# A change to a kernel

A Trainium2 kernel in raw Bass. Each change is traced through the code before it is run; then its result is given, and at the end why.

## The inputs

From the reference program:

~~~python
kernel_name = 'mk_cond_resid_d4_seqx_r2_62f061'
~~~

The reference program's inputs, by name, type and shape:

~~~text
x: float32 [2, 2048, 512]
cond_1024: float32 [2, 512]
L0_cond_Wx: float32 [512, 512]
L0_cond_Wh: float32 [512, 512]
L0_cond_b: float32 [512]
L2_cond_W_ih: float32 [512, 512]
L2_cond_W_hh: float32 [512, 512]
L2_cond_b_ih: float32 [512]
L2_cond_b_hh: float32 [512]
L3_cond_Wz: float32 [1024, 512]
L3_cond_bz: float32 [512]
L3_cond_Wr: float32 [1024, 512]
L3_cond_br: float32 [512]
L3_cond_Wh: float32 [1024, 512]
L3_cond_bh: float32 [512]
L3_cond_Wp: float32 [512, 512]
L3_cond_bp: float32 [512]
~~~

## The kernel

This version passes the check below. Parts that the changes do not touch are left out, as marked.

~~~python
import concourse.bass as bass
from concourse import mybir
from contextlib import ExitStack
B, T, D = 2, 2048, 512
P = 128
QUAD = 32
NJ = P // QUAD
KT = D // P
STEPS = QUAD // B
ROWS = STEPS * B
CHUNKS = T // STEPS
PROP = 4
LAG = 2
GROUPS = STEPS // PROP
HALF = STEPS // 2
AHEAD = STEPS * LAG
GATE_PIECES = ((0, PROP), (PROP, HALF), (HALF, STEPS))
KH = KT // 2
W = P // 2
PARTS = 3
SPLIT_OPS = (2 * PARTS - 1) * KT
def cond_resid_kernel(nc, xT, condT, w_rnn_x, w_rnn_h, b_rnn, w_ih, w_hh, b_ih, b_hh,
# ... lines 23 to 27 left out
    with ctx:
        def sb(name, *free, dtype=fp32):
            return ctx.enter_context(nc.sbuf_tensor(name, [P, *free], dtype))[:]
        def sem(name):
            return ctx.enter_context(nc.semaphore(name))
        def piece_sems(name):
            return [sem(name + "_low"), sem(name + "_high")]
        rnn_x = sb("rnn_x", KT, D)
        rnn_h = sb("rnn_h", KT, NJ, P)
        rnn_h_parts = sb("rnn_h_parts", KT, NJ, PARTS, P, dtype=bf16)
        z_h_parts = sb("z_h_parts", KT, NJ, PARTS, P, dtype=bf16)
        ih = sb("ih", KT, D)
        hh = sb("hh", KT, D)
        rcz_x = sb("rcz_x", KT, NJ, 3 * P)
        r_h = sb("r_h", KT, D)
        z_h = sb("z_h", KT, NJ, P)
        c_h = sb("c_h", KT, D)
# ... lines 45 to 51 stand in the diff
        cond = sb("cond", KT, B)
        ones = sb("ones", QUAD)
        x_next = sb("x_next", KT, ROWS)
        x_mid = sb("x_mid", KT, ROWS)
        rnn_hist = sb("rnn_hist", KT, ROWS)
        rnn_rows = sb("rnn_rows", P)
        gates_rows = sb("gates_rows", 3, P)
        rnn_seeds = sb("rnn_seeds", STEPS, P)
        gates_seeds = sb("gates_seeds", STEPS, 3, P)
        x1 = sb("x1", KT, ROWS)
        qx = sb("qx", KT, ROWS)
        qx_half = sb("qx_half", 2, ROWS)
        qx_sum = sb("qx_sum", ROWS)
        logit = sb("logit", ROWS)
        top = sb("top", STEPS)
        shifted = sb("shifted", ROWS)
        expd = sb("expd", ROWS)
        denom = sb("denom", STEPS)
        inv = sb("inv", STEPS)
        weight = sb("weight", ROWS)
# ... lines 72 to 78 stand in the diff
        y = sb("y", KT, ROWS)
        h_term = sb("h_term", KT, B)
        h_term_a = sb("h_term_a", KT, B)
        h_term_T = sb("h_term_T", KT, QUAD)
        l_state, l_pre = sb("l_state", KT, PARTS, B), sb("l_pre", KT, B)
        l_T, z_T = sb("l_T", KT, QUAD), sb("z_T", KT, QUAD)
# ... lines 85 to 91 left out
        def part(h, q, k=slice(0, KT)):
            k0, k1 = (k.start, k.stop) if isinstance(k, slice) else (k, k + 1)
            first = B * SCAN * k0 + SCAN - 1 + q
            words = h[:, first:first + B * SCAN * (k1 - k0) - SCAN + 1:SCAN]
            return words.rearrange("p (k b) -> p k b", b=B) if isinstance(k, slice) else words
# ... lines 97 to 108 left out
        ps_z, ps_l, ps_mid, ps_p = (bank(n) for n in ("ps_z", "ps_l", "ps_mid", "ps_p"))
# ... lines 110 to 113 left out
        p_T = sb("p_T", KT, QUAD)
        logits_at, rnn_in_at = slice(0, ROWS), slice(3 * P, 4 * P)
        loaded_rnn, loaded_ih, loaded_gru = sem("loaded_rnn"), sem("loaded_ih"), sem("loaded_gru")
        x_next_loaded, x_mid_loaded, stored = sem("x_next_loaded"), sem("x_mid_loaded"), sem("stored")
        banks_clear, banks_open, ones_set, states_set = sem("banks_clear"), sem("banks_open"), sem("ones_set"), sem("states_set")
        h_term_product, h_term_T_done = sem("h_term_product"), sem("h_term_T_done")
        h_term_a_done, h_term_ready = sem("h_term_a_done"), sem("h_term_ready")
        l_seeded, l_product, l_T_done, l_pre_done, l_tanh_done = (
            sem(n) for n in ("l_seeded", "l_product", "l_T_done", "l_pre_done", "l_tanh_done"))
        l_state_done, l_rest_done, l_ready = sem("l_state_done"), sem("l_rest_done"), sem("l_ready")
        cond_split, rnn_weight_parts = sem("cond_split"), sem("rnn_weight_parts")
        c_weights_halved = sem("c_weights_halved")
        loaded_z, z_weight_parts = sem("loaded_z"), sem("z_weight_parts")
        h_rest_done, h_parts_ready, z_pre_done = sem("h_rest_done"), sem("h_parts_ready"), sem("z_pre_done")
        r_seeded, r_product = sem("r_seeded"), piece_sems("r_product")
        r_T_done, r_tanh_done = piece_sems("r_T_done"), piece_sems("r_tanh_done")
        z_seeded, z_product, z_T_done, z_tanh_done = (sem(n) for n in ("z_seeded", "z_product", "z_T_done", "z_tanh_done"))
        c_seeded, c_product = sem("c_seeded"), piece_sems("c_product")
        c_T_done = piece_sems("c_T_done")
        c_and_kept_done, c_tanh_high_done = sem("c_and_kept_done"), sem("c_tanh_high_done")
        rh_ready = piece_sems("rh_ready")
        state_ready, h_pre_ready = piece_sems("state_ready"), piece_sems("h_pre_ready")
        p_seeded, p_product, p_T_done = sem("p_seeded"), sem("p_product"), sem("p_T_done")
        x1_done, qx_done, qx_half_done, qx_sum_done = (sem(n) for n in ("x1_done", "qx_done", "qx_half_done", "qx_sum_done"))
# ... lines 138 to 146 stand in the diff
        y_ready, x3_ready = sem("y_ready"), sem("x3_ready")
        def after(engine, semaphore, count):
            if not isinstance(count, int) or count > 0:
                engine.wait_ge(semaphore, count)
        def running(i):
            if not isinstance(i, int):
                return True, True, True, True
            return i < CHUNKS, 1 <= i <= CHUNKS, LAG <= i, i + 2 < CHUNKS
        def next_rnn(i):
            return not isinstance(i, int) or i + 1 < CHUNKS
        def next_gru(i):
            return not isinstance(i, int) or LAG <= i + 1 < CHUNKS + LAG
        def group(i, u):
            return GROUPS * (i - LAG) + u // PROP + 1
        def scanned(i, t, u):
            if u % PROP == PROP - 1:
                return h_pre, h_pre_ready, group(i, u)
            return h_odd if u % 2 else h_even, state_ready, t + AHEAD + 1
        def entering(u):
            return h_even if u % 2 else h_odd
        def rnn_behind(i, u):
            return not isinstance(i, int) or 0 < STEPS * i + u <= STEPS * CHUNKS
        def last_step(i, u):
            return isinstance(i, int) and i == CHUNKS + LAG - 1 and u == STEPS - 1
        def rnn_runs(i, u):
            return not isinstance(i, int) or STEPS * i + u < STEPS * CHUNKS
# ... lines 173 to 182 left out
        def _(sp):
            sp.dma_start(x_next[:, :, :], xT[0, :, :, :]).then_inc(x_next_loaded, 16)
            for tile, dram in ((rnn_x, w_rnn_x), (bias_rnn, b_rnn), (cond, condT), (rnn_h.rearrange("p k j n -> p k (j n)"), w_rnn_h)):
                sp.dma_start(tile, dram).then_inc(loaded_rnn, 16)
            sp.dma_start(x_mid[:, :, :], xT[0, :, :, :]).then_inc(x_mid_loaded, 16)
            for tile, dram in ((hh, w_hh), (bias_ih, b_ih), (bias_hh, b_hh), (ih, w_ih)):
                sp.dma_start(tile, dram).then_inc(loaded_ih, 16)
            def spill_rnn(chunk):
                sp.wait_ge(rnn_rows_done, chunk + 1)
                for half in range(2):
                    after(sp, rnn_fetched[half], 16 * B * chunk)
                sp.dma_start(rnn_spill, rnn_rows[:, :]).then_inc(rnn_spilled, 16)
            def fetch_rnn(chunk, half):
                steps = slice(HALF * half, HALF * (half + 1))
                sp.wait_ge(rnn_spilled, 16 * (chunk + 1))
# ... lines 198 to 201 left out
            def fetch_gates(chunk, piece, gru_step=None):
                first, last = GATE_PIECES[piece]
                steps = slice(first, last)
                if piece == 0:
                    sp.wait_ge(gates_spilled, 16 * (chunk + 1))
                if gru_step is not None:
                    sp.wait_ge(rh_ready[0], gru_step + AHEAD)
                for b in range(B):
                    for gates, row in ((slice(0, 2), b), (slice(2, 3), PARTS * b)):
                        sp.dma_start(gates_seeds[row:P:QUAD, steps, gates, :],
                                     gates_spill.rearrange("(j t b) g n -> j t b g n", j=NJ, b=B)[:, steps, b, gates, :])\
                          .then_inc(gates_fetched[piece], 16)
            sp.wait_ge(rnn_in_product, 1)
            sp.dma_start(x_next[:, :, :], xT[1, :, :, :]).then_inc(x_next_loaded, 16)
            sp.wait_ge(seeds_clear, 3)
# ... lines 217 to 219 left out
            sp.dma_start(z_h.rearrange("p k j n -> p k (j n)"), w_z_h).then_inc(loaded_z, 16)
            for tile, dram in ((rcz_x[:, :, :, 0:2 * P], w_rc_x), (rcz_x[:, :, :, 2 * P:3 * P], w_z_x.rearrange("p k (j n) -> p k j n", j=NJ)), (bias_rcz, b_rcz), (bias_p, b_p), (r_h, w_r_h), (c_h, w_c_h), (prop_w, w_p)):
                sp.dma_start(tile, dram).then_inc(loaded_gru, 16)
            def iteration(i):
                rnn, mid, gru, proj = running(i)
                if proj:
                    sp.wait_ge(rnn_in_product, i + 2)
                    sp.dma_start(x_next[:, :, :], xT[i + 2, :, :, :]).then_inc(x_next_loaded, 16)
                if mid and (not isinstance(i, int) or i < CHUNKS):
                    sp.wait_ge(x1_done, i)
                    sp.dma_start(x_mid[:, :, :], xT[i, :, :, :]).then_inc(x_mid_loaded, 16)
                if next_rnn(i):
                    spill_rnn(i + 1)
                if gru:
                    fetch_gates(i - LAG, 2, STEPS * (i - LAG) + PROP - 1)
                if next_rnn(i):
                    fetch_rnn(i + 1, 0)
                if mid:
                    if gru:
# ... lines 239 to 246 stand in the diff
                if next_rnn(i):
                    fetch_rnn(i + 1, 1)
                if gru:
                    sp.wait_ge(y_ready, STEPS * (i - LAG + 1))
                    sp.dma_start(out[i - LAG, :, :, :], y[:, :, :]).then_inc(stored, 16)
            all_iterations(sp, iteration)
            sp.wait_ge(stored, 16 * CHUNKS)
        @block.gpsimd
        def _(pool):
            tt = nc.gpsimd.tensor_tensor
            nc.gpsimd.memset(ones[:, :], 1.0).then_inc(ones_set, 1)
            nc.gpsimd.memset(rnn_seeds[:, :, :], 0.0).then_inc(seeds_clear, 1)
            nc.gpsimd.memset(gates_seeds[:, :, :, :], 0.0).then_inc(seeds_clear, 1)
            nc.gpsimd.memset(zeros[:, :], 0.0).then_inc(seeds_clear, 1)
            pool.wait_ge(loaded_rnn, 16 * 4)
            pool.wait_ge(loaded_ih, 16 * 4)
            pool.wait_ge(h_term_T_done, 1)
            tt(h_term_a[:, :, :], h_term_T[:, :, 0:B], bias_hh[:, :].unsqueeze(2).to_broadcast([P, KT, B]), ALU.add).then_inc(h_term_a_done, 1)
# ... lines 265 to 270 stand in the diff
                pool.wait_ge(ready[1], count)
                rows = slice(B * u, B * (u + 1))
                tt(y[:, :, rows], x3[:, :, rows], part(h, 0), ALU.add).then_inc(y_ready, 1)
            def split(i, u):
                t = STEPS * i + u
                pool.wait_ge(l_state_done, t + 1)
                tt(l_state[:, :, 1, :], l_state[:, :, 0, :], top_halves(l_state[:, :, 0, :]), ALU.subtract).then_inc(l_rest_done, 1)
# ... lines 278 to 280 left out
                tt(l_state[:, :, 2, :], l_state[:, :, 1, :], top_halves(l_state[:, :, 1, :]), ALU.subtract).then_inc(l_ready, 1)
            def by_step(tile):
                return tile.rearrange("p (t b) -> p t b", b=B)
            def iteration(i):
                rnn, mid, gru, proj = running(i)
                if gru:
                    after(pool, stored, 16 * (i - LAG))
                for u in range(STEPS):
                    if gru and u > 0:
                        output(i, u - 1)
                    if mid and u == 5:
                        pool.wait_ge(expd_done, i)
                        tt(denom[:, :], by_step(expd[:, :])[:, :, 0], by_step(expd[:, :])[:, :, 1], ALU.add).then_inc(denom_done, 1)
                    if rnn_behind(i, u):
                        split(i, u - 1)
                    if mid and u == 0:
                        pool.wait_ge(l_tanh_done, STEPS * i)
                        pool.wait_ge(x_mid_loaded, 16 * i)
                        tt(x1[:, :, :], x_mid[:, :, :], rnn_hist[:, :, :], ALU.add).then_inc(x1_done, 1)
                    if mid and u == 1:
                        pool.wait_ge(x1_done, i)
                        for k in range(KT):
                            last = tt(by_step(qx[:, k, :]), by_step(x1[:, k, :]), cond[:, k, :].unsqueeze(1).to_broadcast([P, STEPS, B]), ALU.mult)
                        last.then_inc(qx_done, 1)
                    if mid and u == 2:
                        pool.wait_ge(qx_done, i)
                        tt(qx_half[:, :, :], qx[:, 0:2, :], qx[:, 2:4, :], ALU.add).then_inc(qx_half_done, 1)
                        pool.wait_ge(qx_half_done, i)
                        tt(qx_sum[:, :], qx_half[:, 0, :], qx_half[:, 1, :], ALU.add).then_inc(qx_sum_done, 1)
                    if mid and u == 4:
                        pool.wait_ge(top_done, i)
                        tt(by_step(shifted[:, :]), by_step(logit[:, :]), top[:, :].unsqueeze(2).to_broadcast([P, STEPS, B]),
                           ALU.subtract).then_inc(shifted_done, 1)
                    if mid and u == 5:
                        pool.wait_ge(inv_done, i)
                        tt(by_step(weight[:, :]), by_step(expd[:, :]), inv[:, :].unsqueeze(2).to_broadcast([P, STEPS, B]),
                           ALU.mult).then_inc(weight_done, 1)
                        pool.wait_ge(weight_done, i)
# ... lines 319 to 330 stand in the diff
                if gru:
                    output(i, STEPS - 1)
                    pool.wait_ge(y_ready, STEPS * (i - LAG + 1))
                if mid:
                    tt(x3[:, :, :], x2[:, :, :], mid_tanh[:, :, :], ALU.add).then_inc(x3_ready, 1)
                    pool.wait_ge(x3_ready, i)
# ... lines 337 to 347 stand in the diff
                    for j in range(NJ):
                        last = nc.tensor.matmul(psum[QUAD * j:QUAD * j + B, 0:P], stationary(k), w[:, k, P * j:P * (j + 1)],
                                                start=False, stop=(k == KT - 1), skip_group_check=True)
                return last
            def product_in_parts(psum, state_parts, w_parts, tiles=range(KT)):
                for k in tiles:
                    for q in range(PARTS):
                        for j in range(NJ):
                            last = nc.tensor.matmul(psum[QUAD * j:QUAD * j + PARTS * B, 0:P], state_parts(k), w_parts[:, k, j, q, :],
                                                    start=False, stop=(k == KT - 1 and q == PARTS - 1), skip_group_check=True)
                return last
            def halved_product(pair, at, stationary, w, ready, count, done, early=((0, 0), (0, 1), (1, 0))):
                def piece(k, n):
                    for j in range(NJ):
                        last = nc.tensor.matmul(pair[QUAD * j:QUAD * j + B, n, at:at + W], stationary(k), w[:, k, P * j + W * n:P * j + W * (n + 1)],
                                                start=False, stop=(k == KT - 1), skip_group_check=True)
                    return last
                pe.wait_ge(ready[0], count)
                for k, n in early:
                    piece(k, n)
                pe.wait_ge(ready[1], count)
                for n in range(2):
                    for k in range(KT):
                        if (k, n) not in early:
                            last = piece(k, n)
                    last.then_inc(done[n], 1)
            def open_bank(psum):
                for j in range(NJ):
                    last = nc.tensor.matmul(psum[QUAD * j:QUAD * (j + 1), 0:P], zeros[:, :], rnn_x[:, 0, 0:P], start=True, stop=True)
# ... lines 377 to 386 stand in the diff
            pe.wait_ge(seeds_clear, 3)
            for psum in (ps_l, ps_z, ps_p, ps_r[:, 0, :], ps_r[:, 1, :], ps_c[:, 0, :], ps_c[:, 1, :]):
                open_bank(psum).then_inc(banks_open, 1)
            project_rnn_input(1)
            pe.wait_ge(loaded_ih, 16 * 4)
            product(ps_mid, B, lambda k: cond[:, k, :], columns(hh)).then_inc(h_term_product, 1)
            pe.wait_ge(states_set, 1)
            pe.wait_ge(ones_set, 1)
            pe.wait_ge(rnn_weight_parts, SPLIT_OPS)
# ... lines 396 to 409 stand in the diff
                if gru:
# ... lines 411 to 416 stand in the diff
                    if not gru:
                        pe.wait_ge(l_seeded, t + 1)
                    after(pe, l_ready, t)
                    state = lambda k: rows_of(top_halves(l_state[:, k, :, :]))
                    product_in_parts(ps_l, state, rnn_h_parts, range(0, 1))
                    if advance is not None:
                        advance()
                    product_in_parts(ps_l, state, rnn_h_parts, range(1, KT)).then_inc(l_product, 1)
                elif advance is not None:
                    advance()
            def propagation(g):
                for n, k in enumerate(PIECES):
                    pe.wait_ge(h_pre_ready[n], g)
                    last = seeded_product(ps_p, lambda k: part(h_pre, 0, k), prop_w, range(k.start, k.stop))
                last.then_inc(p_product, 1)
            for i in range(LAG):
                if i == 1:
                    pe.wait_ge(loaded_gru, 16 * 7)
                for u in range(STEPS):
# ... lines 436 to 440 left out
                    if i > 0 and u == 11:
                        project_gates(i)
                    if u == 15:
                        project_rnn_input(i + 2)
# ... lines 445 to 457 stand in the diff
                pe.reg_add(even, even, 2)
                pe.reg_add(odd, odd, 2)
            def pair_of_steps(rnn):
                step(rnn, True, even, 0)
                step(rnn, True, odd, 1, two_steps_on)
            def next_group():
# ... lines 464 to 470 stand in the diff
                    return "chunks_" + name + "_" + part
                def arm(part):
                    return nc.body(label(part), valid_engines=[pe.engine])
                pe.addr_align(256, offset=0, max_nops=0)
                pe.br(label("pair"))
                with arm("pair"):
                    pair_of_steps(rnn)
                    pe.br_lt(even, stop, on_true=label("pair"), on_false=label("group"))
                with arm("group"):
                    propagation(groups)
                    pe.br_lt(even, after_mid, on_true=label("early"), on_false=label("late"))
                with arm("early"):
                    pe.br_lt(even, after_logits, on_true=label("logits"), on_false=label("mid"))
                with arm("logits"):
                    softmax_logits(chunk)
                    next_group()
                    pe.br(label("pair"))
                with arm("mid"):
                    project_mid(chunk)
                    next_group()
                    pe.br(label("pair"))
                with arm("late"):
                    pe.br_lt(even, after_gates, on_true=label("gates"), on_false=label("last"))
                with arm("gates"):
                    project_gates(chunk)
                    next_group()
# ... lines 497 to 503 stand in the diff
                nc.switch_bb(label("done"))
            def last_chunk():
                pe.br("tail_pair")
                with nc.body("tail_pair", valid_engines=[pe.engine]):
                    pair_of_steps(False)
                    pe.br_lt(even, stop, on_true="tail_pair", on_false="tail_group")
                with nc.body("tail_group", valid_engines=[pe.engine]):
                    propagation(groups)
                    next_group()
                    pe.br_lt(even, STEPS * (CHUNKS + LAG) - PROP, on_true="tail_pair", on_false="tail_end")
# ... lines 514 to 521 left out
        def _(dve):
            tt = nc.vector.tensor_tensor
            for psum in (ps_r[:, 0, :], ps_r[:, 1, :], ps_z, ps_c[:, 0, :], ps_c[:, 1, :], ps_l, ps_mid, ps_p):
                last = nc.vector.memset(psum[:, :], 0.0)
            last.then_inc(banks_clear, 1)
# ... lines 527 to 530 left out
            for n, k in enumerate(((0, KH), (KH, KT))):
                nc.vector.memset(rh[:, k[0]:k[1], :], 0.0).then_inc(rh_ready[n], AHEAD - 1)
            for h in (h_even, h_odd):
                last = nc.vector.memset(part(h, 2), 0.0)
            last.then_inc(h_parts_ready, AHEAD - 1)
            dve.wait_ge(banks_clear, 4)
            def transposed(tile, psum):
                return nc.vector.transpose(tile, psum[:, 0:P])
            def transpose_piece(n, product, pair, at, pieces, T_done, count):
                dve.wait_ge(product[n], count)
                nc.vector.transpose(pieces[n].rearrange("p k r -> p (k r)"), pair[:, n, at:at + W]).then_inc(T_done[n], 1)
            def flat(tile):
                return tile.rearrange("p k r -> p (k r)")
            def rnn_input_rows(chunk):
                dve.wait_ge(rnn_in_product, chunk + 1)
                after(dve, rnn_spilled, 16 * chunk)
                tt(rnn_rows[:, :], ps_mid[:, rnn_in_at], bias_rnn[:, :], ALU.add).then_inc(rnn_rows_done, 1)
            dve.wait_ge(loaded_rnn, 16 * 4)
            rnn_input_rows(0)
            for n, k in enumerate(PIECES):
                nc.vector.tensor_copy(part(h_odd, 0, k), cond[:, k, :]).then_inc(state_ready[n], AHEAD)
            nc.vector.tensor_copy(l_state[:, :, 0, :], cond[:, :, :]).then_inc(cond_split, 1)
            dve.wait_ge(cond_split, 1)
            tt(l_state[:, :, 1, :], l_state[:, :, 0, :], top_halves(l_state[:, :, 0, :]), ALU.subtract).then_inc(cond_split, 1)
            dve.wait_ge(cond_split, 2)
            tt(l_state[:, :, 2, :], l_state[:, :, 1, :], top_halves(l_state[:, :, 1, :]), ALU.subtract).then_inc(states_set, 1)
            def split_weights(w, w_parts, done, ops):
                for n in ops:
# ... lines 559 to 562 left out
                    else:
                        tt(w[:, k, :, :], w[:, k, :, :], w_parts[:, k, :, stage // 2, :], ALU.subtract).then_inc(done, 1)
            split_weights(rnn_h, rnn_h_parts, rnn_weight_parts, range(SPLIT_OPS))
            dve.wait_ge(h_term_product, 1)
            transposed(flat(h_term_T[:, :, :]), ps_mid).then_inc(h_term_T_done, 1)
            rnn_input_rows(1)
            dve.wait_ge(states_set, 1)
            def rnn_T(i, u):
                dve.wait_ge(l_product, STEPS * i + u + 1)
                transposed(flat(l_T[:, :, :]), ps_l).then_inc(l_T_done, 1)
# ... lines 573 to 577 left out
            def split_state(i, u):
                t = STEPS * (i - LAG) + u
                h = entering(u)
                dve.wait_ge(state_ready[1], t + AHEAD)
                after(dve, y_ready, t - 1)
                tt(part(h, 1), part(h, 0), part_top(h, 0), ALU.subtract).then_inc(h_rest_done, 1)
# ... lines 584 to 586 left out
                tt(part(h, 2), part(h, 1), part_top(h, 1), ALU.subtract).then_inc(h_parts_ready, 1)
            def iteration(i):
                rnn, mid, gru, proj = running(i)
                for u in range(STEPS):
                    t = STEPS * (i - LAG) + u
# ... lines 592 to 596 left out
                    if gru:
# ... lines 598 to 600 left out
                        transpose_piece(1, r_product, ps_r, R_AT, r_T, r_T_done, t + 1)
                        for n, k in enumerate(PIECES):
                            dve.wait_ge(r_tanh_done[n], t + 1)
                            nc.vector.scalar_tensor_tensor(rh[:, k, :], r_tanh[:, k, :], 1.0, part(entering(u), 0, k), ALU.add, ALU.mult).then_inc(rh_ready[n], 1)
                        dve.wait_ge(z_product, t + 1)
# ... lines 606 to 628 stand in the diff
                    if mid and u == 5:
                        dve.wait_ge(denom_done, i)
                        nc.vector.reciprocal(inv[:, :], denom[:, :]).then_inc(inv_done, 1)
                    if gru:
                        transpose_piece(0, c_product, ps_c, C_AT, c_T, c_T_done, t + 1)
                        dve.wait_ge(z_tanh_done, t + 1)
                        nc.vector.scalar_tensor_tensor(scan_add[:, :, :, 1], z_tanh[:, :, :], 1.0, part(entering(u), 0), ALU.add, ALU.mult).then_inc(c_and_kept_done, 1)
                        transpose_piece(1, c_product, ps_c, C_AT, c_T, c_T_done, t + 1)
                        h, ready, _ = scanned(i, t, u)
                        for n, k in enumerate(PIECES):
# ... lines 639 to 642 left out
                            nc.vector.tensor_tensor_scan(scan_row(h, k),
                                                         scan_mul[:, k, :, :].rearrange("p k b s -> p (k b s)"),
                                                         scan_add[:, k, :, :].rearrange("p k b s -> p (k b s)"),
                                                         0.0, ALU.mult, ALU.add).then_inc(ready[n], 1)
                    if u % PROP == PROP - 1 and gru and not last_step(i, u):
                        dve.wait_ge(p_product, group(i, u))
                        transposed(flat(p_T[:, :, :]), ps_p).then_inc(p_T_done, 1)
                    if isinstance(i, int) and i == LAG - 1:
                        if u < 10:
# ... lines 652 to 657 stand in the diff
        def _(act):
            def seed(psum, rows):
                return nc.scalar.activation(psum[:, 0:P], rows, ACT.Copy)
            def seed_pair(pair, at, rows):
                return nc.scalar.activation(pair[:, :, at:at + W], rows.rearrange("p (h n) -> p h n", h=2), ACT.Copy)
            def seed_rnn(i, u):
                if u % HALF == 0:
# ... lines 665 to 677 stand in the diff
                if u < STEPS - 1:
                    seed_gate(i, u + 1, gate, psum, T_done, seeded)
                elif next_gru(i):
                    seed_gate(i + 1, 0, gate, psum, T_done, seeded)
            def rnn_state(i, u):
                act.wait_ge(l_pre_done, STEPS * i + u + 1)
                nc.scalar.activation(l_state[:, :, 0, :], l_pre[:, :, :], ACT.Tanh).then_inc(l_state_done, 1)
            def rnn_tanh(i, u):
                if u == 0 and not (isinstance(i, int) and i == 0):
                    act.wait_ge(x1_done, i)
                nc.scalar.activation(rnn_hist[:, :, B * (u % STEPS):B * (u % STEPS + 1)], l_pre[:, :, :], ACT.Tanh).then_inc(l_tanh_done, 1)
            act.wait_ge(banks_open, 7)
            act.wait_ge(states_set, 1)
            def iteration(i):
                rnn, mid, gru, proj = running(i)
                for u in range(STEPS):
                    t = STEPS * (i - LAG) + u
                    if rnn_behind(i, u) and not gru:
                        rnn_state(i, u - 1)
# ... lines 697 to 705 stand in the diff
                            nc.scalar.activation(r_tanh[:, k, :], r_T[n][:, :, 0:B], ACT.Tanh, scale=0.5).then_inc(r_tanh_done[n], 1)
                            if rnn_behind(i, u):
                                if n == 0:
                                    rnn_state(i, u - 1)
                                else:
                                    rnn_tanh(i, u - 1)
                        if rnn:
# ... lines 713 to 719 stand in the diff
                        nc.scalar.activation(scan_mul[:, :, :, 1], z_tanh[:, :, :], ACT.Copy, bias=1.0, scale=-1.0)
# ... lines 721 to 726 stand in the diff
                        act.wait_ge(shifted_done, i)
                        nc.scalar.activation(expd[:, :], shifted[:, :], ACT.Exp).then_inc(expd_done, 1)
                    if u % PROP == PROP - 1:
                        if gru and not last_step(i, u):
                            for n, k in enumerate(PIECES):
                                if n == 0:
                                    act.wait_ge(p_T_done, group(i, u))
                                nc.scalar.activation(part(h_odd, 0, k), p_T[:, k, 0:B], ACT.Tanh).then_inc(state_ready[n], 1)
                            seed(ps_p, bias_p[:, :]).then_inc(p_seeded, 1)
                            seed_next_gate(i, u, 1, ps_c, c_T_done[1], c_seeded)
                if isinstance(i, int) and i == LAG - 1:
                    act.wait_ge(loaded_gru, 16 * 7)
# ... lines 739 to 745 stand in the diff
    import concourse.bacc as bacc
    from concourse.bass_utils import run_bass_kernel_spmd
    a = {k: np.asarray(v) for k, v in inputs.items()}
    def by_feature(w):
        rest = w.shape[1:]
        w = w.reshape(NJ, KT, QUAD, *rest)
        return np.ascontiguousarray(np.swapaxes(w, 1, 2).reshape(P, KT, *rest))
    def by_row(b):
        return np.ascontiguousarray(np.repeat(b.reshape(NJ, P), QUAD, axis=0))
    Wr, Wz, Wh = a["L3_cond_Wr"], a["L3_cond_Wz"], a["L3_cond_Wh"]
    rc = np.stack([Wr[:D].reshape(D, NJ, P), Wh[:D].reshape(D, NJ, P)], axis=2).reshape(D, NJ, 2 * P)
    x = a["x"].reshape(B, CHUNKS, STEPS, NJ, KT, QUAD).transpose(1, 3, 5, 4, 2, 0)
    x = np.ascontiguousarray(x.reshape(CHUNKS, P, KT, ROWS))
    arrays = {
# ... lines 760 to 763 left out
        "w_rc_x": by_feature(rc), "w_z_x": by_feature(Wz[:D]),
        "w_r_h": by_feature(Wr[D:]), "w_z_h": by_feature(Wz[D:]), "w_c_h": by_feature(Wh[D:]),
# ... lines 766 to 777 left out
~~~

## The check

Each version is built for the chip and then run in the instruction-level simulator with its race detector on. The run must end, and the outputs must be finite and agree with the reference within bounds. A version can fail by a data race, a semaphore race, a deadlock, NaN or inf, wrong values, a read of memory that it has not written, or a refusal by the build. The simulator fills memory that was never written with NaN and refuses most reads of bytes that still belong to an earlier tile. The race detector takes semaphore waits and drains, with what follows from them, as order. Queue order serves between TensorE's matmuls and transposes, except in the row-tile case below; on another engine it does not order a compute instruction's write after an earlier compute instruction's read, whatever the distance. It also counts as data races, when nothing orders them, two engines on one PSUM bank and 32-partition quadrant, reads included; two matmuls from different row tiles of one tiling mode into one bank and quadrant; and two Pool instructions in which different Q7 cores both read or both write the same 16 partitions, the cores being counted from each operand's start partition. A wait on an engine's compute instruction covers its earlier compute instructions. Most reads of SBUF or PSUM bytes last written under another tensor's name are refused, padding included.

## Change 1, to the kernel above

~~~diff
--- before.py
+++ after.py
@@ -45,7 +45,9 @@
         prop_w = sb("prop_w", KT, D)
         bias_ih = sb("bias_ih", KT)
         bias_hh = sb("bias_hh", KT)
-        bias_rnn = sb("bias_rnn", P)
+        mid_seeds = sb("mid_seeds", 2, P)
+        h_rows, bias_rnn = mid_seeds[:, 0, :], mid_seeds[:, 1, :]
+        h_rep = sb("h_rep", KT, ROWS)
         bias_rcz = sb("bias_rcz", 3, P)
         bias_p = sb("bias_p", P)
         zeros = sb("zeros", QUAD)
@@ -72,7 +74,6 @@
         weight1 = sb("weight1", ROWS)
         x2 = sb("x2", KT, ROWS)
         mid_T = sb("mid_T", KT, ROWS)
-        mid_pre = sb("mid_pre", KT, ROWS)
         mid_tanh = sb("mid_tanh", KT, ROWS)
         x3_new = sb("x3_new", KT, ROWS)
         x3 = sb("x3", KT, ROWS)
@@ -138,9 +139,11 @@
         logit_product, logit_done, top_done, shifted_done = (sem(n) for n in ("logit_product", "logit_done", "top_done", "shifted_done"))
         expd_done, denom_done, inv_done, weight_done = (sem(n) for n in ("expd_done", "denom_done", "inv_done", "weight_done"))
         weight1_done, x2_done, mid_product, mid_T_done = (sem(n) for n in ("weight1_done", "x2_done", "mid_product", "mid_T_done"))
-        mid_pre_done, mid_tanh_done, x3_new_done, gates_in_product = (sem(n) for n in ("mid_pre_done", "mid_tanh_done", "x3_new_done", "gates_in_product"))
-        rc_rows_done, z_rows_done = sem("rc_rows_done"), sem("z_rows_done")
+        mid_tanh_done, x3_new_done, gates_in_product = (sem(n) for n in ("mid_tanh_done", "x3_new_done", "gates_in_product"))
+        gates_rows_done = sem("gates_rows_done")
         rnn_in_product, rnn_rows_done = sem("rnn_in_product"), sem("rnn_rows_done")
+        mid_seeded, gates_in_seeded = sem("mid_seeded"), sem("gates_in_seeded")
+        h_rep_ready, h_rows_done = sem("h_rep_ready"), sem("h_rows_done")
         rnn_spilled, gates_spilled, seeds_clear = sem("rnn_spilled"), sem("gates_spilled"), sem("seeds_clear")
         rnn_fetched = [sem("rnn_fetched_0"), sem("rnn_fetched_1")]
         gates_fetched = [sem("gates_fetched_%d" % first) for first, _ in GATE_PIECES]
@@ -239,8 +242,7 @@
                         sp.wait_ge(rh_ready[0], STEPS * i + PROP)
                     for piece in range(3):
                         after(sp, gates_fetched[piece], 16 * 2 * B * (i - 1))
-                    sp.wait_ge(rc_rows_done, i)
-                    sp.wait_ge(z_rows_done, i)
+                    sp.wait_ge(gates_rows_done, i)
                     sp.dma_start(gates_spill, gates_rows[:, :, :]).then_inc(gates_spilled, 16)
                     fetch_gates(i - 1, 0)
                     fetch_gates(i - 1, 1, STEPS * (i - LAG) + STEPS - 1 if gru else None)
@@ -265,6 +267,10 @@
             pool.wait_ge(h_term_a_done, 1)
             tt(h_term[:, :, :], h_term_a[:, :, :], bias_ih[:, :].unsqueeze(2).to_broadcast([P, KT, B]), ALU.add).then_inc(h_term_ready, 1)
             pool.wait_ge(h_term_ready, 1)
+            for k in range(KT):
+                last = tt(h_rep[:, k, :].rearrange("p (t b) -> p t b", b=B), zeros[:, :].rearrange("p (t b) -> p t b", b=B),
+                          h_term[:, k, :].unsqueeze(1).to_broadcast([P, STEPS, B]), ALU.add)
+            last.then_inc(h_rep_ready, 1)
             def output(i, u):
                 t = STEPS * (i - LAG) + u
                 h, ready, count = scanned(i, t, u)
@@ -319,12 +325,6 @@
                         tt(weight1[:, :], weight[:, :], ones[:, :], ALU.add).then_inc(weight1_done, 1)
                         pool.wait_ge(weight1_done, i)
                         tt(x2[:, :, :], x1[:, :, :], weight1[:, :].unsqueeze(1).to_broadcast([P, KT, ROWS]), ALU.mult).then_inc(x2_done, 1)
-                    if mid and u == 8:
-                        pool.wait_ge(mid_T_done, i)
-                        for k in range(KT):
-                            last = tt(by_step(mid_pre[:, k, :]), by_step(mid_T[:, k, :]),
-                                      h_term[:, k, :].unsqueeze(1).to_broadcast([P, STEPS, B]), ALU.add)
-                        last.then_inc(mid_pre_done, 1)
                     if mid and u == 9:
                         pool.wait_ge(mid_tanh_done, i)
                         tt(x3_new[:, :, :], x2[:, :, :], mid_tanh[:, :, :], ALU.add).then_inc(x3_new_done, 1)
@@ -337,11 +337,11 @@
             all_iterations(pool, iteration)
         @block.tensor
         def _(pe):
-            def product(psum, rows, stationary, weights, width=P, tiles=range(KT)):
-                for k in tiles:
+            def product(psum, rows, stationary, weights, width=P, seeded=False):
+                for k in range(KT):
                     for j in range(NJ):
                         last = nc.tensor.matmul(psum[QUAD * j:QUAD * j + rows, 0:width], stationary(k), weights(k, j),
-                                                start=(k == 0), stop=(k == KT - 1))
+                                                start=(k == 0 and not seeded), stop=(k == KT - 1), skip_group_check=seeded)
                 return last
             def seeded_product(psum, stationary, w, tiles):
                 for k in tiles:
@@ -377,10 +377,12 @@
                 return last
             def columns(w):
                 return lambda k, j: w[:, k, P * j:P * (j + 1)]
-            def project_rnn_input(chunk, x_due=None, rows_due=None):
+            def project_rnn_input(chunk, x_due=None):
                 pe.wait_ge(x_next_loaded, 16 * (chunk + 1) if x_due is None else x_due)
-                after(pe, rnn_rows_done, chunk if rows_due is None else rows_due)
-                product(ps_mid[:, rnn_in_at], ROWS, lambda k: x_next[:, k, :], columns(rnn_x)).then_inc(rnn_in_product, 1)
+                seeded = chunk is None or chunk > LAG
+                if not seeded:
+                    after(pe, rnn_rows_done, chunk)
+                product(ps_mid[:, rnn_in_at], ROWS, lambda k: x_next[:, k, :], columns(rnn_x), seeded=seeded).then_inc(rnn_in_product, 1)
             pe.wait_ge(banks_clear, 1)
             pe.wait_ge(loaded_rnn, 16 * 4)
             project_rnn_input(0)
@@ -396,14 +398,19 @@
             def softmax_logits(i):
                 pe.wait_ge(qx_sum_done, i)
                 for j in range(NJ):
-                    last = nc.tensor.matmul(ps_mid[QUAD * j:QUAD * (j + 1), logits_at], ones[:, :], qx_sum[:, :], start=True, stop=True)
+                    nc.tensor.matmul(ps_mid[QUAD * j:QUAD * (j + 1), logits_at], ones[:, :], qx_sum[:, :], start=True, stop=True)
+                for j in range(NJ):
+                    last = nc.tensor.matmul(ps_mid[QUAD * j:QUAD * (j + 1), :], zeros.bitcast(bf16)[:, 0:QUAD], rnn_h_parts[:, 0, :, 0, :],
+                                            start=False, stop=True, skip_group_check=True)
                 last.then_inc(logit_product, 1)
             def project_mid(i):
                 pe.wait_ge(x2_done, i)
-                product(ps_mid, ROWS, lambda k: x2[:, k, :], columns(ih)).then_inc(mid_product, 1)
+                pe.wait_ge(mid_seeded, i)
+                product(ps_mid, ROWS, lambda k: x2[:, k, :], columns(ih), seeded=True).then_inc(mid_product, 1)
             def project_gates(i):
                 pe.wait_ge(x3_new_done, i)
-                product(ps_mid, ROWS, lambda k: x3_new[:, k, :], lambda k, j: rcz_x[:, k, j, :], 3 * P).then_inc(gates_in_product, 1)
+                pe.wait_ge(gates_in_seeded, i)
+                product(ps_mid, ROWS, lambda k: x3_new[:, k, :], lambda k, j: rcz_x[:, k, j, :], 3 * P, seeded=True).then_inc(gates_in_product, 1)
             def rows_of(words):
                 return words.rearrange("p q b -> p (q b)")
             def step(rnn, gru, t, u, advance=None):
@@ -411,6 +418,7 @@
                     h = entering(u)
                     halved_product(ps_r, R_AT, lambda k: part(h, 0, k), r_h, state_ready, t, r_product)
                     pe.wait_ge(h_parts_ready, t)
+                    pe.wait_ge(z_seeded, t)
                     product_in_parts(ps_z, lambda k: state_columns(h, k), z_h_parts).then_inc(z_product, 1)
                     halved_product(ps_c, C_AT, lambda k: rh[:, k, :], c_h, rh_ready, t, c_product)
                 if rnn:
@@ -445,13 +453,12 @@
             pe.wait_ge(r_seeded, 1)
             pe.wait_ge(c_seeded, 1)
             pe.wait_ge(p_seeded, 1)
-            pe.wait_ge(z_seeded, 1)
             pe.wait_ge(c_weights_halved, 1)
             pe.wait_ge(z_weight_parts, SPLIT_OPS)
-            names = ("even", "odd", "stop", "groups", "chunk", "after_logits", "after_mid", "after_gates", "x_due", "rows_due")
-            even, odd, stop, groups, chunk, after_logits, after_mid, after_gates, x_due, rows_due = (pe.alloc_register(n) for n in names)
+            names = ("even", "odd", "stop", "groups", "chunk", "after_logits", "after_mid", "after_gates", "x_due")
+            even, odd, stop, groups, chunk, after_logits, after_mid, after_gates, x_due = (pe.alloc_register(n) for n in names)
             turns = {even: AHEAD, odd: AHEAD + 1, stop: AHEAD + PROP, groups: 1, chunk: LAG, after_logits: AHEAD + PROP + 1,
-                     after_mid: AHEAD + 2 * PROP + 1, after_gates: AHEAD + 3 * PROP + 1, x_due: 16 * (LAG + 3), rows_due: LAG + 2}
+                     after_mid: AHEAD + 2 * PROP + 1, after_gates: AHEAD + 3 * PROP + 1, x_due: 16 * (LAG + 3)}
             for register, value in turns.items():
                 pe.reg_mov(register, value)
             def two_steps_on():
@@ -464,7 +471,7 @@
                 pe.reg_add(stop, stop, PROP)
                 pe.reg_add(groups, groups, 1)
             def next_chunk():
-                for register, gain in ((chunk, 1), (after_logits, STEPS), (after_mid, STEPS), (after_gates, STEPS), (x_due, 16), (rows_due, 1)):
+                for register, gain in ((chunk, 1), (after_logits, STEPS), (after_mid, STEPS), (after_gates, STEPS), (x_due, 16)):
                     pe.reg_add(register, register, gain)
             def chunks(name, last, rnn, rnn_in):
                 def label(part):
@@ -497,7 +504,7 @@
                     pe.br(label("pair"))
                 with arm("last"):
                     if rnn_in:
-                        project_rnn_input(None, x_due, rows_due)
+                        project_rnn_input(None, x_due)
                     next_group()
                     next_chunk()
                     pe.br_lt(chunk, last, on_true=label("pair"), on_false=label("done"))
@@ -606,23 +613,14 @@
                         transposed(flat(z_T[:, :, :]), ps_z).then_inc(z_T_done, 1)
                         dve.wait_ge(z_T_done, t + 1)
                         summed_parts(z_pre, z_T[:, :, 0:PARTS * B].rearrange("p k (b q) -> p k b q", b=B)).then_inc(z_pre_done, 1)
-                    if u == 0 and mid and next_rnn(i):
-                        rnn_input_rows(i + 1)
+                    if u == 0 and isinstance(i, int) and i == 1:
+                        rnn_input_rows(2)
+                        dve.wait_ge(h_rep_ready, 1)
+                        transposed(h_rows, flat(h_rep[:, :, :])).then_inc(h_rows_done, 1)
                     if mid and u == 8:
                         dve.wait_ge(mid_product, i)
                         transposed(flat(mid_T[:, :, :]), ps_mid).then_inc(mid_T_done, 1)
-                    if mid and u == 12:
-                        dve.wait_ge(gates_in_product, i)
-                        if isinstance(i, int) and i == 1:
-                            dve.wait_ge(loaded_gru, 16 * 7)
-                        after(dve, gates_spilled, 16 * (i - 1))
-                        tt(gates_rows[:, 0:2, :].rearrange("p g n -> p (g n)"), ps_mid[:, 0:2 * P],
-                           bias_rcz[:, 0:2, :].rearrange("p g n -> p (g n)"), ALU.add).then_inc(rc_rows_done, 1)
-                    if mid and u == 13:
-                        tt(gates_rows[:, 2, :], ps_mid[:, 2 * P:3 * P], bias_rcz[:, 2, :], ALU.add).then_inc(z_rows_done, 1)
                     if mid and u == 4:
-                        dve.wait_ge(logit_product, i)
-                        nc.vector.tensor_scalar(logit[:, :], ps_mid[:, logits_at], float(D) ** -0.5, None, ALU.mult).then_inc(logit_done, 1)
                         dve.wait_ge(logit_done, i)
                         pair = logit[:, :].rearrange("p (t b) -> p t b", b=B)
                         tt(top[:, :], pair[:, :, 0], pair[:, :, 1], ALU.max).then_inc(top_done, 1)
@@ -652,6 +650,7 @@
                             dve.wait_ge(loaded_z, 16)
                             split_weights(z_h, z_h_parts, z_weight_parts, range(2 * u, 2 * u + 2))
                         if u == 14:
+                            dve.wait_ge(loaded_gru, 16 * 7)
                             nc.vector.tensor_scalar(c_h[:, :, :], c_h[:, :, :], 0.5, None, ALU.mult).then_inc(c_weights_halved, 1)
             all_iterations(dve, iteration)
         @block.scalar
@@ -665,13 +664,13 @@
                     act.wait_ge(rnn_fetched[u // HALF], 16 * B * (i + 1))
                 after(act, l_T_done, STEPS * i + u)
                 seed(ps_l, rnn_seeds[:, u, :]).then_inc(l_seeded, 1)
-            def seed_gate(i, u, gate, psum, T_done, seeded):
+            def seed_gate(i, u, gate, psum, T_done, seeded, count=1):
                 for piece, (first, _) in enumerate(GATE_PIECES):
                     if u == first:
                         act.wait_ge(gates_fetched[piece], 16 * 2 * B * (i - LAG + 1))
                 after(act, T_done, STEPS * (i - LAG) + u)
                 if gate == 2:
-                    seed(psum, gates_seeds[:, u, gate, :]).then_inc(seeded, 1)
+                    seed(psum, gates_seeds[:, u, gate, :]).then_inc(seeded, count)
                 else:
                     seed_pair(psum, R_AT if gate == 0 else C_AT, gates_seeds[:, u, gate, :]).then_inc(seeded, 1)
             def seed_next_gate(i, u, gate, psum, T_done, seeded):
@@ -697,9 +696,31 @@
                         rnn_tanh(i, u - 1)
                     if rnn and not gru:
                         seed_rnn(i, u)
+                    if mid and u == 0 and next_rnn(i) and not (isinstance(i, int) and i == 1):
+                        act.wait_ge(rnn_in_product, i + 2)
+                        after(act, rnn_spilled, 16 * (i + 1))
+                        nc.scalar.activation(rnn_rows[:, :], ps_mid[:, rnn_in_at], ACT.Copy).then_inc(rnn_rows_done, 1)
+                    if mid and u == 4:
+                        act.wait_ge(logit_product, i)
+                        nc.scalar.activation(logit[:, :], ps_mid[:, logits_at], ACT.Copy, scale=float(D) ** -0.5).then_inc(logit_done, 1)
+                    if mid and u == 5:
+                        act.wait_ge(logit_done, i)
+                        if isinstance(i, int) and i == 1:
+                            act.wait_ge(h_rows_done, 1)
+                        if next_rnn(i):
+                            act.wait_ge(rnn_rows_done, i + 2)
+                        nc.scalar.activation(ps_mid.rearrange("p (g n) -> p g n", g=4)[:, 0:4:3, :], mid_seeds[:, :, :], ACT.Copy).then_inc(mid_seeded, 1)
                     if mid and u == 9:
-                        act.wait_ge(mid_pre_done, i)
-                        nc.scalar.activation(mid_tanh[:, :, :], mid_pre[:, :, :], ACT.Tanh).then_inc(mid_tanh_done, 1)
+                        act.wait_ge(mid_T_done, i)
+                        nc.scalar.activation(mid_tanh[:, :, :], mid_T[:, :, :], ACT.Tanh).then_inc(mid_tanh_done, 1)
+                    if mid and u == 10:
+                        if isinstance(i, int) and i == 1:
+                            act.wait_ge(loaded_gru, 16 * 7)
+                        nc.scalar.activation(ps_mid[:, 0:3 * P], bias_rcz[:, :, :].rearrange("p g n -> p (g n)"), ACT.Copy).then_inc(gates_in_seeded, 1)
+                    if mid and u == 12:
+                        act.wait_ge(gates_in_product, i)
+                        after(act, gates_spilled, 16 * (i - 1))
+                        nc.scalar.activation(gates_rows[:, :, :].rearrange("p g n -> p (g n)"), ps_mid[:, 0:3 * P], ACT.Copy).then_inc(gates_rows_done, 1)
                     if gru:
                         for n, k in enumerate(PIECES):
                             act.wait_ge(r_T_done[n], t + 1)
@@ -713,7 +734,6 @@
                             seed_rnn(i, u)
                     if gru:
                         seed_next_gate(i, u, 0, ps_r, r_T_done[1], r_seeded)
-                        seed_next_gate(i, u, 2, ps_z, z_T_done, z_seeded)
                         act.wait_ge(z_pre_done, t + 1)
                         nc.scalar.activation(z_tanh[:, :, :], z_pre[:, :, :], ACT.Tanh, scale=-0.5).then_inc(z_tanh_done, 1)
                         act.wait_ge(z_tanh_done, t + 1)
@@ -721,6 +741,7 @@
                         for n, k in enumerate(PIECES):
                             act.wait_ge(c_T_done[n], t + 1)
                             nc.scalar.activation(scan_add[:, k, :, 0], c_T[n][:, :, 0:B], ACT.Tanh).then_inc((c_and_kept_done, c_tanh_high_done)[n], 1)
+                        seed_next_gate(i, u, 2, ps_z, z_T_done, z_seeded)
                         if u % PROP < PROP - 1:
                             seed_next_gate(i, u, 1, ps_c, c_T_done[1], c_seeded)
                     if mid and u == 4:
@@ -739,7 +760,7 @@
                     seed(ps_p, bias_p[:, :]).then_inc(p_seeded, 1)
                     for gate, psum, T_done, seeded in ((0, ps_r, r_T_done[1], r_seeded), (2, ps_z, z_T_done, z_seeded),
                                                        (1, ps_c, c_T_done[1], c_seeded)):
-                        seed_gate(i + 1, 0, gate, psum, T_done, seeded)
+                        seed_gate(i + 1, 0, gate, psum, T_done, seeded, AHEAD if gate == 2 else 1)
             all_iterations(act, iteration)
 def kernel(**inputs):
     import numpy as np
~~~

### Trace

1. The diff, hunk by hunk.
- Tiles: `mid_seeds` [P,2,128] holds `h_rows` and `bias_rnn`; `h_rep` is new; `mid_pre` is gone.
- Semaphores: `mid_pre_done`, `rc_rows_done`, `z_rows_done` go; `gates_rows_done`, `mid_seeded`, `gates_in_seeded`, `h_rep_ready`, `h_rows_done` come.
- SP: the spill of gates waits on `gates_rows_done`.
- Pool: builds `h_rep`; the u==8 add is removed.
- PE: `product` gains `seeded`; rnn input from chunk 3 on, mid and gates accumulate on seeds; logits gain four zero matmuls over the whole of `ps_mid`; `z_seeded` is waited per step; register `rows_due` goes.
- DVE: only chunk 2's rnn rows remain in the loop, plus the `h_rows` transpose; the gate and logit evacuations go; `loaded_gru` moves to u==14.
- ACT: rnn rows, logits, two seeds, mid tanh and gate rows; the z seed comes later in the step, its first increment being AHEAD.

2. Are the written-bits set before `start=False`? The Trainium skill on PSUM says that ACT writes leave the bits alone and that a `first_mm` matmul clears the bank in its quadrants. In `softmax_logits` the four start=True matmuls clear all 512 columns and set 0:32. The four zero matmuls write [32,512] per quadrant, so columns 32:512 are overwritten with 0 and marked, and 0:32 get +0. From there to the next `softmax_logits`, every write to `ps_mid` is start=False. Bits are set for mid (0:128), gates (0:384) and rnn input (384:512).

3. Operands of the zero matmul: `zeros.bitcast(bf16)` is [P,64], cut to 32; `rnn_h_parts[:, 0, :, 0, :]` is 4x128 = 512 bf16 columns. `seeds_clear` 3 and `rnn_weight_parts` SPLIT_OPS were both waited for by PE, and the parts are finite. One bank, K=128, both operands bf16: legal.

4. Could the zeros wipe an rnn product in 384:512 that is still unread? In gru iterations ACT reads it at the start of u==0, before `rnn_tanh(i, -1)`. Pool's x1 waits `l_tanh_done` 16*i, then qx, then `qx_sum_done` i, on which PE waits. The wait covers the earlier copy. For i=1, DVE reads chunk 2 at u==0. PE's place for `softmax_logits(1)` is in lines left out; any place from step 2 on is after `l_ready` values that depend on DVE's u==1 work, past that read.

5. Chunk numbers. Chunks 0, 1, 2 use start=True and the DVE bias. At i=1, u=15 chunk 3 > LAG is seeded; the seed was put down at i=1, u==5. At i=2 ACT waits `rnn_in_product` 4 (chunks 0..3) and `rnn_spilled` 48 (chunks 0..2), and writes rows 3, so `rnn_rows_done` becomes 4; at u==5 it waits i+2 = 4. At the last, i = CHUNKS-2 copies chunk CHUNKS-1; later iterations skip both copy and wait by `next_rnn`. The counts fit SP's `chunk + 1`.

6. The seed at u==5 writes groups 0 and 3 by `0:4:3`, two by 128 against `mid_seeds`. Write after read: logits are closed by `logit_done`, rnn rows by `rnn_rows_done`. PE waits `mid_seeded` in `project_mid`, before the rnn input as well.

7. The seed at u==10 covers 0:384 and leaves 384:512. DVE's read of mid is closed by `mid_T_done` at u==9. PE waits `gates_in_seeded`. ACT reads 0:384 at u==12 after `gates_in_product`. Can PE's rnn input, in the same bank, meet that read? For gru, PE first passes `state_ready` and `h_pre_ready` of u 14 and 15, which rest on later ACT tanhs. For i=1, step 15 waits `l_seeded`, incremented by an ACT seed after u==12. No overlap is possible.

8. Values of `h_rows`. `h_rep[32j+q, k, r]` = h_term for b = r%2. The 32x32 block transpose gives row 32j+r, column 32k+q, exactly the layout that `transposed(mid_T, ps_mid)` undoes. Pool reads `zeros`, its own memset: PE waited `seeds_clear` 3 before `h_term_product`, DVE then `h_term_T_done`, Pool waits on that. `h_term` has its own wait. DVE waits `h_rep_ready`, ACT waits `h_rows_done`. The `b_rnn` DMA writes the other half of the tile.

9. Waits that left with removed blocks. `mid_tanh` is rewritten by ACT while Pool's `x3` read it in the previous iteration: `mid_T_done` i rests on `mid_product`, `x2_done` i, a later Pool instruction. `mid_T` rewritten by DVE: `mid_product` rests on `mid_seeded` i, after ACT's earlier tanh. `logit` rewritten by ACT: `logit_product` i rests on `qx_sum_done` i, after Pool's last shift, which itself waited `top_done`. `rnn_rows` and `gates_rows` have `rnn_spilled` and `gates_spilled` 16*(i-1). `c_h` is halved by DVE after `loaded_gru` at u==14, and `bias_rcz` is guarded on ACT at i=1.

10. The z seed. Its first increment is 32; PE's first gru t is AHEAD = 32. Step 0 adds 1, giving 33 for t=33; the last step needs no further seed. ACT writes after `z_T_done`. PE's product now waits for it explicitly, since the seed follows the c tanh. Does the later read of `gates_seeds` meet SP's refetch? Piece 0 refetch waits `rh_ready[0]` 16*i+4: less 31 initial, that is step 4 of the chunk; step 3's z seed was read at ACT u=2, ahead of `r_tanh` of u=4. Piece 1 waits for step 15's rh, piece 2 for step 3 of the next chunk. All later.

11. Is there a cycle from ACT's new waits? At u==4 `logit_product` needs PE step 3, propagation 1 and Pool's u==2 work, with ACT's u=3 work finished. DVE's top then waits only on the ACT logit at the head of u==4, and exp stands at its end. At u==9 `mid_T_done` needs PE past step 7 and DVE's u==8. At u==12 `gates_in_product` needs `x3_new_done`, Pool u==9, from ACT u==9, and the u==10 seed. At u==0 `rnn_in_product` needs PE's end of the previous chunk and an x_next load issued at the top of SP's previous iteration. Each looks backward.

12. Space: `mid_seeds` adds 512 bytes over `bias_rnn`, `h_rep` 512, `mid_pre` gives back 512: net growth 512 bytes. ACT Copy with a float scale or none, 32-bit PSUM writes: legal.

13. Weighing: no fault was found. The riskiest access is the zero matmul overwriting 384:512 of `ps_mid`; in the gru loop it is held behind ACT's row copy by `pe.wait_ge(qx_sum_done, i)`. What remains open is the unseen placement in the first chunks and how the builder takes the 3-D moving operand. The forecast is a pass.

Verdict before the run: it passes the check (chance of passing: 82 in 100).

### Result

The version passed the check. It also gave the right result on a Trainium2 chip.

## Why change 1 passed

A near version failed with a data race:

~~~text
PsumBankConflict: PSUM bank conflict (core 0): PE WRITE(ps_z) and the earlier Activation WRITE(ps_z) both use PSUM bank 0, partitions 0-31, and nothing orders them: the earlier instruction is Activation instruction #116 and engine PE is only synchronized with Activation instructions through #115.
Prior Instruction I-8516 : ACT Activation wait:S[z_T_done]>=1 out=[dt.float32@ps_z_set:[[512, 128], [1, 128]]] in=[dt.float32@gates_seeds_set+640:[[6144, 128], [1, 128]], 0, 1, 0] func=ActivationFunctionType.Copy  update:S[z_seeded]++1
[cut]
~~~

From that version to this one:

~~~diff
--- before.py
+++ after.py
@@ -419,4 +419,5 @@
                     halved_product(ps_r, R_AT, lambda k: part(h, 0, k), r_h, state_ready, t, r_product)
                     pe.wait_ge(h_parts_ready, t)
+                    pe.wait_ge(z_seeded, t)
                     product_in_parts(ps_z, lambda k: state_columns(h, k), z_h_parts).then_inc(z_product, 1)
                     halved_product(ps_c, C_AT, lambda k: rh[:, k, :], c_h, rh_ready, t, c_product)
@@ -453,5 +454,4 @@
             pe.wait_ge(c_seeded, 1)
             pe.wait_ge(p_seeded, 1)
-            pe.wait_ge(z_seeded, 1)
             pe.wait_ge(c_weights_halved, 1)
             pe.wait_ge(z_weight_parts, SPLIT_OPS)
@@ -665,5 +665,5 @@
                 after(act, l_T_done, STEPS * i + u)
                 seed(ps_l, rnn_seeds[:, u, :]).then_inc(l_seeded, 1)
-            def seed_gate(i, u, gate, psum, T_done, seeded):
+            def seed_gate(i, u, gate, psum, T_done, seeded, count=1):
                 for piece, (first, _) in enumerate(GATE_PIECES):
                     if u == first:
@@ -671,5 +671,5 @@
                 after(act, T_done, STEPS * (i - LAG) + u)
                 if gate == 2:
-                    seed(psum, gates_seeds[:, u, gate, :]).then_inc(seeded, 1)
+                    seed(psum, gates_seeds[:, u, gate, :]).then_inc(seeded, count)
                 else:
                     seed_pair(psum, R_AT if gate == 0 else C_AT, gates_seeds[:, u, gate, :]).then_inc(seeded, 1)
@@ -761,5 +761,5 @@
                     for gate, psum, T_done, seeded in ((0, ps_r, r_T_done[1], r_seeded), (2, ps_z, z_T_done, z_seeded),
                                                        (1, ps_c, c_T_done[1], c_seeded)):
-                        seed_gate(i + 1, 0, gate, psum, T_done, seeded)
+                        seed_gate(i + 1, 0, gate, psum, T_done, seeded, AHEAD if gate == 2 else 1)
             all_iterations(act, iteration)
 def kernel(**inputs):
~~~

The easiest place to break was the z seed in `ps_z`. Before the change ACT issued `seed_next_gate(i, u, 2, ...)` ahead of the z tanh and c tanh. PE's next `state_ready` wait, fed by a scan that needs those tanhs, therefore covered the seed. The change puts it behind the last c tanh, so within a group `state_ready` and `h_parts_ready` reach only the instructions before it.

The near version waited for `z_seeded` once, before the loop. Its message shows the gap: the seed is Activation #116 and PE is synchronized through #115. Offset 640 = 384 + 256 is step 1, gate 2, and `wait:S[z_T_done]>=1` agrees. The PE write is not printed in full; it is likely the z product at register value 33.

This version has `pe.wait_ge(z_seeded, t)` in each step. The register starts at `AHEAD` = 32, so the first seed increments by `AHEAD`; the next makes 33 for t = 33. At group ends the propagation tanhs come after the seed and would cover it anyway.

The rule is the checker's, repeated by the message: a wait on an engine's compute instruction covers its earlier compute instructions, not its later ones, and two engines on one bank and quadrant need an order. The Trainium skill's page on PSUM makes such a collision a hardware error.

The trace in hindsight. Step 10 decided it: "PE's product now waits for it explicitly, since the seed follows the c tanh", with 32 then 33 recounted correctly. It did not spell out that the old order relied on `state_ready`, and step 13 named the zero matmul as riskiest instead. Step 4 (place of `softmax_logits(1)`) and step 7 (order of step 15 and the rnn input for i = 1) rested partly on left-out lines. The pass settles those placements for the simulator, and that the builder takes the 3-D moving operand; the separate chip run gave the right result.

To carry over. When a PSUM seed is moved later on its engine, check whether the consumer's waits still reach an instruction at or after it. If not, it needs an order that does, as here its own wait per step, with the starting count matched to the register.
